# A change to a kernel

A Trainium2 kernel in raw Bass. Each change is traced through the code before it is run; then its result is given, and at the end why.

## The inputs

The reference program's inputs, by name, type and shape:

~~~text
L0_attn_a_x: float32 [8, 512, 128]
L0_attn_a_time_maa_x: float32 [128]
L0_attn_a_time_maa_w: float32 [128]
L0_attn_a_time_maa_k: float32 [128]
L0_attn_a_time_maa_v: float32 [128]
L0_attn_a_time_maa_r: float32 [128]
L0_attn_a_time_maa_g: float32 [128]
L0_attn_a_time_maa_w1: float32 [128, 160]
L0_attn_a_time_maa_w2: float32 [5, 32, 128]
L0_attn_a_time_decay: float32 [128]
L0_attn_a_time_decay_w1: float32 [128, 64]
L0_attn_a_time_decay_w2: float32 [64, 128]
L0_attn_a_time_faaaa: float32 [16, 8]
L0_attn_a_W_r: float32 [128, 128]
L0_attn_a_W_k: float32 [128, 128]
L0_attn_a_W_v: float32 [128, 128]
L0_attn_a_W_g: float32 [128, 128]
L0_attn_a_W_o: float32 [128, 128]
L0_attn_a_ln_gamma: float32 [128]
L0_attn_a_ln_beta: float32 [128]
L0_attn_b_Wq: float32 [128, 128]
L0_attn_b_Wk: float32 [128, 128]
L0_attn_b_Wv: float32 [128, 128]
L0_attn_b_Wo: float32 [128, 128]
L0_attn_b_Wqp: float32 [128, 128]
L0_attn_b_Wkp: float32 [128, 128]
L0_attn_b_lambda_raw: float32 [16]
L0_ffn_router_w: float32 [8, 128]
L0_ffn_w1: float32 [8, 256, 128]
L0_ffn_w2: float32 [8, 128, 256]
~~~

## The kernel

This version passes the check below. Parts that the changes do not touch are left out, as marked.

~~~python
from contextlib import ExitStack
import numpy as np
import concourse.bass as bass
from concourse import mybir
ALU = mybir.AluOpType
ACT = mybir.ActivationFunctionType
F32 = mybir.dt.float32
F32R = mybir.dt.float32r
BF16 = mybir.dt.bfloat16
AX_X = mybir.AxisListType.X
P = 128
NB = 8
# ... lines 13 to 18 left out
NE = 8
# ... lines 20 to 23 left out
HC = 2
# ... lines 25 to 124 left out
        self.engine, self.order, self.start, self.each, self.n = engine, order, call * each, each, 0
# ... lines 126 to 177 left out
def rwkv_phase(nc, rows, loads, following, rest):
# ... lines 179 to 185 left out
    with ExitStack() as ctx:
# ... lines 187 to 190 left out
        def sem(name):
            return ctx.enter_context(nc.semaphore(f"rwkv_{name}"))
# ... lines 193 to 200 left out
        xT = sb("xT", [P, T + 1])
# ... lines 202 to 232 left out
        ps_t = ps_p[1]
        prepared = sem("prepared")
        turned = sem("turned")
        xT_ready = sem("xT_ready")
# ... lines 237 to 266 left out
        def _(pe):
            mm = nc.tensor.matmul
            def turn(b, first):
# ... lines 270 to 272 left out
                for t in range(TC):
                    last = nc.tensor.transpose(ps_t[:, t * P:(t + 1) * P], norm.xn[:, t * P:(t + 1) * P], ident[:])
                last.then_inc(turned, 1)
            def product(b, s, n, first, start, width, moving):
# ... lines 277 to 283 left out
                mm(out[0:width, :], w[0:moving.shape[0], start:start + width], moving, start=True,
# ... lines 285 to 289 left out
            def term(b, s, f, first):
# ... lines 291 to 296 left out
                mm(ps_m[(f + s) % 2][:], w[rows, W_LORA2 + f * P:W_LORA2 + (f + 1) * P], src[rows, :],
# ... lines 298 to 314 left out
            def spread_v(b, s, n, first):
# ... lines 316 to 322 left out
                mm(ps_v[n % 2][:], takes, v_high[rows, s, :], start=True, stop=False)
                mm(ps_v[n % 2][:], takes, v_low[rows, s, :], start=False, stop=True).then_inc(vj_done, 1)
            def sum_k(b, half, first):
# ... lines 326 to 328 left out
                for q in range(4):
                    last = mm(ps_y[32 * q:32 * q + 32, :], sel[:, 32 * half:32 * half + 32],
                              rs[:, 4 * half + q, :], start=(half == 0), stop=False)
                last.then_inc(sum_done, 1)
            def add_bonus(b):
                pe.wait_ge(y_order, b * STEPS + BONUS)
                for q in range(4):
                    last = mm(ps_y[32 * q:32 * q + 32, :], ident[:, 32 * q:32 * q + 32], bonus[:], start=False, stop=True)
                last.then_inc(sum_done, 1)
            def sum_ruk(b):
                pe.wait_ge(ruk_ready, b + 1)
                pe.wait_ge(added, b + 1)
                mm(ps_s[:], sel[:, SUM_HEAD:SUM_HEAD + P], ruk[:], start=True, stop=True).then_inc(s_done, 1)
            def centre(b):
                pe.wait_ge(y_copied, b + 1)
                mm(ps_y[:], sel[:, CENTRE:CENTRE + P], y[:], start=True, stop=True).then_inc(s_done, 1)
            def variance(b):
                pe.wait_ge(square_ready, b + 1)
                mm(ps_s[:], sel[:, MEAN_HEAD:MEAN_HEAD + P], square[:], start=True, stop=True).then_inc(s_done, 1)
            def output(b):
                pe.wait_ge(y_order, b * STEPS + GATED)
                for t in range(TC):
                    last = mm(ps_s[:, t * P:(t + 1) * P], z[:, t * P:(t + 1) * P], w[:, W_O:W_O + P],
# ... lines 352 to 402 left out
        def _(act):
# ... lines 404 to 409 left out
            def front(b, s, slot, first=False):
                p = lambda n: ps_p[n % 2]
                if slot == 0:
# ... lines 413 to 415 left out
                    fn(xT[:, 1:T + 1], ps_t[:], ACT.Copy).then_inc(xT_ready, 1)
# ... lines 417 to 483 left out
        def _(pool):
            tt = nc.gpsimd.tensor_tensor
            def front(b, s, slot, first=False):
                if 2 <= slot < 7:
# ... lines 488 to 492 left out
                    tt(xf[:, (f + s) % 2, :], mixed[:, (f + s) % 2, :], xT[:, 1:T + 1], ALU.add).then_inc(xf_ready, 1)
# ... lines 494 to 520 left out
        def _(v):
            tt, ts, stt = nc.vector.tensor_tensor, nc.vector.tensor_scalar, nc.vector.scalar_tensor_tensor
            nc.vector.memset(xT[:, 0:1], 0.0)
# ... lines 524 to 528 left out
            def front(b, s, slot, first=False):
                p = lambda n: ps_p[n % 2]
                if slot == 0:
                    v.wait_ge(xT_ready, b + 1)
                    tt(xx[:], xT[:, 0:T], ps_t[:], ALU.subtract).then_inc(xx_ready, 1)
                    v.wait_ge(xx_ready, b * 2 + 1)
                    stt(xxx[:], xx[:], col[:, MAA_X:MAA_X + 1], xT[:, 1:T + 1], ALU.mult, ALU.add).then_inc(xx_ready, 1)
# ... lines 536 to 608 left out
def attention_stage(nc, x, ident, minus_half, started, loads, norm, following, soft_flat, value_flat, parts_flat, again,
# ... lines 610 to 617 left out
    FULL = 7 * T
# ... lines 619 to 641 left out
    with ExitStack() as ctx:
# ... lines 643 to 646 left out
        def sem(name):
            return ctx.enter_context(nc.semaphore(f"attn_{name}"))
# ... lines 649 to 675 left out
        xT = [flat_probs[:, 2 * FULL + s * T:2 * FULL + (s + 1) * T] for s in range(2)]
        ps_p, ps_q = ps("ps_p", [P, 2, T]), ps("ps_q", [P, 2, T])
        ps_t, ps_v = ps("ps_t", [P, T]), ps("ps_v", [P, T])
        ps_o, ps_f = ps("ps_o", [P, T]), ps("ps_f", [P, T])
        ps_g, ps_h = [ps_p[:, 0, :], ps_p[:, 1, :], ps_t[:]], [ps_q[:, 0, :], ps_q[:, 1, :], ps_v[:]]
        prepared, zeroed, filled = sem("prepared"), sem("zeroed"), sem("filled")
        LAMBDA_READY, COLUMNS_READY, CAST = 1, 2, 3
        turned, xT_ready = sem("turned"), sem("xT_ready")
# ... lines 684 to 801 left out
        def _(pe):
            mm = nc.tensor.matmul
# ... lines 804 to 806 left out
            def turn(n):
                pe.wait_ge(norm.normed, n + 1)
                if n >= 1:
                    pe.wait_ge(xT_ready, n)
                for t in range(TC):
                    last = nc.tensor.transpose(ps_t[:, t * P:(t + 1) * P], norm.xn[:, t * P:(t + 1) * P], ident[:])
                last.then_inc(turned, 1)
            def phases(n):
                pe.wait_ge(xT_ready, n + 1)
                if n >= 1:
                    pe.wait_ge(tanh_done, n)
                for s, at in enumerate((W_QP, W_KP)):
                    last = mm(ps_p[:, s, :], w[:, at:at + P], xT[n % 2], start=True, stop=True)
                last.then_inc(phase_done, 1)
            def queries_and_keys(n):
                if n >= 1:
                    pe.wait_ge(q_copied, n)
                for s, at in enumerate((W_Q, W_K)):
                    last = mm(ps_q[:, s, :], w[:, at:at + P], xT[n % 2], start=True, stop=True)
                last.then_inc(qk_done, 1)
            def values(n):
                if n >= 1:
                    pe.wait_ge(v_copied, n)
                for t in range(TC):
                    last = mm(ps_v[:, t * P:(t + 1) * P], xT[n % 2][:, t * P:(t + 1) * P], w[:, W_V:W_V + P],
                              start=True, stop=True)
                last.then_inc(v_done, 1)
            def mean(name, b):
# ... lines 835 to 837 left out
                mm(ps_f[:], mean_head[:], soft[:, s, :], start=True, stop=True).then_inc(f_done, 1)
            def scores_for_maximum(u, m):
# ... lines 840 to 849 left out
                def score(m, i, **flags):
                    t, h, _ = MAXIMA[m]
                    return mm(tiles(m)[:, i, :], stack[0][q][0:ROWS, h + i, t * P:(t + 1) * P],
                              stack[1][q][0:ROWS, h + i, 0:(t + 1) * P], **flags)
                def close(m, i):
                    t = MAXIMA[m][0]
                    return mm(tiles(m)[:, i, t * P:(t + 1) * P], ident_b[:], mask[:], start=False, stop=True)
                if part == 0:
                    free(m)
                    mm(tiles(m), ident_b[:], mask[:].unsqueeze(1).broadcast_to([P, 4, P]), start=True, stop=False)
# ... lines 860 to 885 left out
            def scores(b, q, k):
# ... lines 887 to 890 left out
                def tile(at, h, j):
                    width = T - j * P
                    return mm(ps_h[n % 3][:, at:at + width], stack[1][q][:, h, j * P:(j + 1) * P],
# ... lines 894 to 906 left out
            def weigh_values(b, g, j):
# ... lines 908 to 913 left out
                for hh in range(4):
                    last = mm(ps_o[32 * hh:32 * hh + 32, j * P:T], v_ones[:, b % 2, j, 4 * g + hh, :],
# ... lines 916 to 930 left out
            def project(b):
                use("FW", b)
                for t in range(TC):
                    last = mm(ps_f[:, t * P:(t + 1) * P], oT[:, t * P:(t + 1) * P], w[:, W_O:W_O + P],
# ... lines 935 to 1002 left out
        def _(act):
            fn = nc.scalar.activation
            def turned_copy(n):
# ... lines 1006 to 1008 left out
                fn(xT[n % 2], ps_t[:], ACT.Copy).then_inc(xT_ready, 1)
# ... lines 1010 to 1091 left out
            def round_weights(n):
                _, w1_cols, w2_cols = again.tiles
                w1_high, _, w2_high, _ = split
# ... lines 1095 to 1098 left out
                if n < 4:
                    cols = slice(n * T, (n + 1) * T)
                    fn(w1_high[:, cols], w1_cols[:, cols], ACT.Copy).then_inc(high_ready[0], 1)
# ... lines 1102 to 1279 left out
        def _(v):
# ... lines 1281 to 1329 left out
            def split_weights(n):
                _, w1_cols, w2_cols = again.tiles
                w1_high, w1_low, w2_high, w2_low = split
                v.wait_ge(high_ready[0], 3 * NB + n + 1)
                if n < 4:
                    cols = slice(n * T, (n + 1) * T)
                    last = tt(w1_low[:, cols], w1_cols[:, cols], w1_high[:, cols].bitcast(F32), ALU.subtract)
# ... lines 1337 to 1454 left out
                scale_circle(1, s, 2)
            for k in range(-8, 0):
                features(2, k)
            for b in range(NB):
                for q in range(2):
                    for k in SLOTS:
                        u = b * 2 + q + 1
                        if u < 2 * NB:
                            take(u, maxima_at(k))
                        between(b, q, k)
            normalise("E1", LAST)
            add_output(LAST)
def moe_phase(nc, phase, rows, loads, norm, ready=None, following=None, output=None):
    x, ident, minus_half, codes, started = rows.x, rows.ident, rows.minus_half, rows.codes, rows.started
    HT = HC * T
    GATE_STEPS = 16
    EARLY = 4
    PIECES = 4
    PIECE = NE * HC * P // PIECES
    WEIGHED_AT = {3: [0], 4: [1, 2], 5: [3, 4]}
    WHEN = {
        1: dict(stats=(0, 0), scale=(0, 0), turn=(0, 1), copies=(0, 1), route=(0, 2), gates=[(0, 2 + n) for n in range(5)],
                fold=(0, 7)),
        2: dict(stats=(0, 1), scale=(0, 2), turn=(0, 3), copies=(0, 4), route=(1, 0), gates=[(1, n) for n in range(5)],
                fold=(1, 5)),
        3: dict(stats=(1, 0), scale=(1, 1), turn=(1, 2), copies=(1, 3), route=(1, 6),
                gates=[(1, 6), (1, 7), (2, 0), (2, 1), (2, 2)], fold=(2, 3)),
    }
    for later in range(4, NB):
        c = later - 2
        WHEN[later] = dict(stats=(c, 0), scale=(c, 1), turn=(c, 2), copies=(c, 3), route=(c, 4),
                           gates=[(c, 5), (c, 6), (c, 7), (c + 1, 0), (c + 1, 1)], fold=(c + 1, 2))
    OUT_SLOT, ADD_SLOT = 5, 6
    def due(stage, b, e):
        return [c for c in WHEN if WHEN[c][stage] == (b, e)]
    def gates_due(b, e):
        return [(c, n) for c in WHEN for n, place in enumerate(WHEN[c]["gates"]) if place == (b, e)]
    def sums_through(g):
        return g // NE * (NE - 1) + g % NE
    with ExitStack() as ctx:
        def sb(name, shape, dt=F32):
            return ctx.enter_context(nc.sbuf_tensor(f"{phase}_{name}", shape, dt))
        def ps(name, shape=(P, 512), dt=F32):
            return ctx.enter_context(nc.psum_tensor(f"{phase}_{name}", list(shape), dt))
        def sem(name):
            return ctx.enter_context(nc.semaphore(f"{phase}_{name}"))
        scratch = [nc.dram_tensor(f"{phase}_gates{s}", (NE * TC, P), F32, kind="Internal").ap() for s in range(2)]
        router, w1_cols, w2_cols = loads.tiles
        if ready is None:
            w1_high, w1_low = (sb(name, [P, NE * HC * P], F32R)[:] for name in ("w1_high", "w1_low"))
            w2_high, w2_low = (sb(name, [P, NE * C], F32R)[:] for name in ("w2_high", "w2_low"))
        else:
            w1_high, w1_low, w2_high, w2_low = ready
        xT = sb("xT", [P, T])
        x_high = sb("x_high", [P, 3, T], F32R)
        x_low = sb("x_low", [P, 3, T], F32R)
        logits = sb("logits", [P, TC, NE])
        code = sb("code", [P, TC, NE])
        first = sb("first", [P, TC, NE])
        second = sb("second", [P, TC, NE])
        rest = sb("rest", [P, TC, NE])
        top = sb("top", [P, 4, TC])
        gap = sb("gap_of_two", [P, TC])
        tanh_gap = sb("tanh_gap", [P, TC])
        share = sb("share", [P, 2, TC])
        gate = sb("gate", [P, NE, TC])
        gate_rows = sb("gate_rows", [NE * TC, P])
        gate_all = sb("gate_all", [P, 2, NE, T])
        hidden = sb("hidden", [P, 2, HT])
        hidden_high = sb("hidden_high", [P, 2, T], F32R)
        hidden_low = sb("hidden_low", [P, 2, T], F32R)
        early_y = sb("early_y", [P, EARLY, T])
        gated = sb("gated", [P, 3, T])
        total = sb("total", [P, 2, T])
        ps_t = ps("ps_t")
        ps_r = ps("ps_r")
        ps_h = [[ps(f"ps_h{s}{k}") for k in range(HC)] for s in range(2)]
        ps_y = [ps(f"ps_y{s}") for s in range(2)]
        if ready is None:
            rounded, split = sem("rounded"), sem("split")
# ... lines 1535 to 1541 stand in the diff
        gate_turned = sem("gate_turned")
        gate_rows_ready = sem("gate_rows_ready")
        gate_kept = sem("gate_kept")
        gate_landed = [[sem(f"gate_landed{s}{half}") for half in range(2)] for s in range(2)]
        up_done = sem("up_done")
        gelu_done = sem("gelu_done")
        down_done = sem("down_done")
        gated_ready = sem("gated_ready")
        summed = sem("summed")
        out_turned = sem("out_turned")
        added = sem("added")
        def w1_piece(n):
            return slice(n * PIECE, (n + 1) * PIECE)
        def w2_first_halves(n):
            half = slice(n * NE // 2, (n + 1) * NE // 2)
            return (w2_cols[:].rearrange("p (e k c) -> p e k c", e=NE, k=HC)[:, half, 0, :],
                    w2_high.rearrange("p (e c) -> p e c", e=NE)[:, half, :],
                    w2_low.rearrange("p (e c) -> p e c", e=NE)[:, half, :])
        block = ctx.enter_context(nc.Block())
        @block.sync
        def _(sp):
            def store(b):
                out, stored = output
                sp.wait_ge(added, b + 1)
                batch = slice(b * T, (b + 1) * T)
                sp.dma_start(out[:, batch], x[:, batch]).then_inc(stored, 16)
            for c in range(NB):
                sp.wait_ge(gate_rows_ready, c + 1)
                sp.dma_start(scratch[c % 2], gate_rows[:]).then_inc(gate_kept, 16)
                sp.wait_ge(gate_kept, 16 * (c + 1))
                if c >= 2:
                    sp.wait_ge(gated_ready, NE * (c - 1))
                for e in range(NE):
                    row = scratch[c % 2][e * TC:(e + 1) * TC, :].rearrange("t p -> (t p)")
                    sp.dma_start(gate_all[:, c % 2, e, :], row.partition_broadcast(P)).then_inc(gate_landed[c % 2][e // 4], 16)
                if output is not None and c >= 3:
                    store(c - 3)
            if output is not None:
                for b in range(NB - 3, NB):
                    store(b)
                sp.wait_ge(output[1], 16 * NB)
        @block.tensor
        def _(pe):
            mm = nc.tensor.matmul
            def turn(c):
# ... lines 1587 to 1599 stand in the diff
                    last = mm(ps_r[:, t * NE:(t + 1) * NE], xT[:, t * P:(t + 1) * P], router[:], start=True, stop=True)
                last.then_inc(logits_done, 1)
            def fold(c):
                pe.wait_ge(gate_order, (c + 1) * GATE_STEPS)
                nc.tensor.transpose(ps_r[0:NE * TC, P:2 * P], gate[:].rearrange("p e t -> p (e t)"),
                                    ident[:]).then_inc(gate_turned, 1)
# ... lines 1606 to 1612 stand in the diff
                    if g >= 2:
                        pe.wait_ge(gelu_done, (g - 2) * HC + k + 1)
# ... lines 1615 to 1622 stand in the diff
                    pe.wait_ge(y_kept, g - 1)
                elif g >= 2:
                    pe.wait_ge(gated_ready, g - 1)
                first, second = slice(e * C, (e + 1) * C), slice((e * HC + 1) * C, (e * HC + 2) * C)
                pe.wait_ge(gelu_done, g * HC + 2)
                mm(ps_y[s][:], w2_cols[:, second], hidden[:, s, T:], start=True, stop=False)
                pe.wait_ge(low_ready, g + 1)
                if ready is None and g in (0, NE // 2):
                    pe.wait_ge(split, W2_STEP[g // (NE // 2)])
                mm(ps_y[s][:], w2_low[:, first], hidden_high[:, s, :], start=False, stop=False)
                mm(ps_y[s][:], w2_high[:, first], hidden_high[:, s, :], start=False, stop=False)
                mm(ps_y[s][:], w2_high[:, first], hidden_low[:, s, :], start=False, stop=True).then_inc(down_done, 1)
# ... lines 1635 to 1640 stand in the diff
                    last = nc.tensor.transpose(ps_t[:, t * P:(t + 1) * P], total[:, b % 2, t * P:(t + 1) * P], ident[:])
# ... lines 1642 to 1649 stand in the diff
                    g = b * NE + e
                    for c in due("turn", b, e):
                        turn(c)
                    for c in due("route", b, e):
                        route(c)
                    for c in due("fold", b, e):
                        fold(c)
                    if e == OUT_SLOT and b >= 1:
                        turn_out(b - 1)
                    if g + 2 < NB * NE:
                        up(g + 2)
                    if g == 0:
                        fold(0)
                    down(g)
            turn_out(NB - 1)
        @block.scalar
        def _(act):
            fn = nc.scalar.activation
            def copies(c):
# ... lines 1669 to 1678 stand in the diff
            def copy_gate(c):
                act.wait_ge(gate_turned, c + 1)
                if c >= 1:
                    act.wait_ge(gate_kept, 16 * c)
                nc.scalar.copy(gate_rows[:], ps_r[0:NE * TC, P:2 * P]).then_inc(gate_rows_ready, 1)
            def gelu(g):
                s = g % 2
                if g >= 2:
                    act.wait_ge(down_done, g - 1)
                act.wait_ge(up_done, g * HC + 1)
                fn(hidden[:, s, 0:T], ps_h[s][0][:], ACT.Gelu)
                fn(hidden_high[:, s, :], ps_h[s][0][:], ACT.Gelu).then_inc(gelu_done, 1)
                act.wait_ge(up_done, g * HC + 2)
                fn(hidden[:, s, T:], ps_h[s][1][:], ACT.Gelu).then_inc(gelu_done, 1)
            def round_w1(n):
                nc.scalar.copy(w1_high[:, w1_piece(n)], w1_cols[:, w1_piece(n)]).then_inc(rounded, 1)
            def round_w2(n):
                source, high, _ = w2_first_halves(n)
                nc.scalar.copy(high, source).then_inc(rounded, 1)
            def keep_y(g):
                act.wait_ge(down_done, g + 1)
                nc.scalar.copy(early_y[:, g, :], ps_y[g % 2][:]).then_inc(y_kept, 1)
            nc.scalar.preload_act_table_set("gelu_and_others")
            copies(0)
            if ready is None:
                loads.wait(act)
                round_w1(0)
                round_w2(0)
                for n in range(1, PIECES):
                    round_w1(n)
                round_w2(1)
            for b in range(NB):
                for e in range(NE):
                    g = b * NE + e
                    gelu(g)
                    if g == 0:
                        halve_gap(0)
                    if g == 1:
                        copy_gate(0)
                    if 2 <= g < EARLY + 2:
                        keep_y(g - 2)
                    for c in due("copies", b, e):
                        copies(c)
                    for c, n in gates_due(b, e):
                        if n == 3:
                            halve_gap(c)
                    for c in due("fold", b, e):
                        copy_gate(c)
        @block.gpsimd
        def _(pool):
            for b in range(NB):
                for e in range(NE):
                    for c in due("stats", b, e):
                        norm.on_pool(pool, c)
            if following is not None:
                following.on_pool(pool, 0)
        @block.vector
        def _(v):
            tt, ts, tr = nc.vector.tensor_tensor, nc.vector.tensor_scalar, nc.vector.tensor_reduce
            stt = nc.vector.scalar_tensor_tensor
            wide = lambda column: column.unsqueeze(2).broadcast_to([P, TC, NE])
            codes_by_tile = codes[:].rearrange("p (t e) -> p t e", t=TC)
            def low_x(c):
                v.wait_ge(x_high_ready, c + 1)
                if c >= 3:
                    v.wait_ge(up_done, (c - 2) * NE * HC)
                tt(x_low[:, c % 3, :], ps_t[:], x_high[:, c % 3, :].bitcast(F32), ALU.subtract).then_inc(x_low_ready, 1)
            def scale(c):
                norm.scale(v, c, (transposed, c) if c else None)
            def gates(c, part):
                at = c * GATE_STEPS
                if part == 0:
                    v.wait_ge(logits_done, c + 1)
                    nc.vector.tensor_copy(logits[:], ps_r[:, 0:TC * NE]).then_inc(gate_order, 1)
                    v.wait_ge(gate_order, at + 1)
                    tr(top[:, 0, :], logits[:], AX_X, ALU.max).then_inc(gate_order, 1)
                    v.wait_ge(gate_order, at + 2)
                    tt(first[:], logits[:], wide(top[:, 0, :]), ALU.is_equal).then_inc(gate_order, 1)
                if part == 1:
                    v.wait_ge(gate_order, at + 3)
# ... lines 1759 to 1811 left out
            def add(b):
                v.wait_ge(out_turned, b + 1)
                rows_of = x[:, b * T:(b + 1) * T]
                tt(rows_of, rows_of, ps_t[:], ALU.add).then_inc(added, 1)
            def split_w1(n):
                v.wait_ge(rounded, W1_STEP[n])
                cols = w1_piece(n)
                tt(w1_low[:, cols], w1_cols[:, cols], w1_high[:, cols].bitcast(F32), ALU.subtract).then_inc(split, 1)
# ... lines 1820 to 1928 left out
~~~

## The check

Each version is built for the chip and then run in the instruction-level simulator with its race detector on. The run must end, and the outputs must be finite and agree with the reference within bounds. A version can fail by a data race, a semaphore race, a deadlock, NaN or inf, wrong values, a read of memory that it has not written, or a refusal by the build. The simulator fills memory that was never written with NaN and refuses most reads of bytes that still belong to an earlier tile. The race detector takes semaphore waits and drains, with what follows from them, as order. Queue order serves between TensorE's matmuls and transposes, except in the row-tile case below; on another engine it does not order a compute instruction's write after an earlier compute instruction's read, whatever the distance. It also counts as data races, when nothing orders them, two engines on one PSUM bank and 32-partition quadrant, reads included; two matmuls from different row tiles of one tiling mode into one bank and quadrant; and two Pool instructions in which different Q7 cores both read or both write the same 16 partitions, the cores being counted from each operand's start partition. A wait on an engine's compute instruction covers its earlier compute instructions. Most reads of SBUF or PSUM bytes last written under another tensor's name are refused, padding included.

## Change 1, to the kernel above

~~~diff
--- before.py
+++ after.py
@@ -1535,7 +1535,7 @@
         W1_STEP, W2_STEP = (1, 3, 4, 5), (2, 6)
         low_ready, y_kept = sem("low_ready"), sem("y_kept")
         transposed = sem("transposed")
-        x_high_ready, x_low_ready = sem("x_high_ready"), sem("x_low_ready")
+        x_high_ready, x_low_ready, xT_ready = sem("x_high_ready"), sem("x_low_ready"), sem("xT_ready")
         logits_done = sem("logits_done")
         gate_order = sem("gate_order")
         tanh_ready = sem("tanh_ready")
@@ -1587,13 +1587,14 @@
                 pe.wait_ge(norm.normed, c + 1)
                 if c >= 1:
                     pe.wait_ge(x_low_ready, c)
+                    pe.wait_ge(xT_ready, c)
                 if c >= 4:
                     pe.wait_ge(added, c - 3)
                 for t in range(TC):
                     last = nc.tensor.transpose(ps_t[:, t * P:(t + 1) * P], norm.xn[:, t * P:(t + 1) * P], ident[:])
                 last.then_inc(transposed, 1)
             def route(c):
-                pe.wait_ge(x_high_ready, c + 1)
+                pe.wait_ge(xT_ready, c + 1)
                 if c >= 1:
                     pe.wait_ge(gate_rows_ready, c)
                 for t in range(TC):
@@ -1606,7 +1607,7 @@
             def up(g):
                 c, e = g // NE, g % NE
                 if e == 0:
-                    pe.wait_ge(x_low_ready, c + 1)
+                    pe.wait_ge(x_high_ready, c + 1)
                 if ready is None and c == 0 and e % 2 == 0:
                     pe.wait_ge(split, W1_STEP[e // 2])
                 for k in range(HC):
@@ -1615,8 +1616,10 @@
                     cols = slice((e * HC + k) * P, (e * HC + k + 1) * P)
                     out = ps_h[g % 2][k]
                     mm(out[:], w1_high[:, cols], x_high[:, c % 3, :], start=True, stop=False)
-                    mm(out[:], w1_high[:, cols], x_low[:, c % 3, :], start=False, stop=False)
-                    mm(out[:], w1_low[:, cols], x_high[:, c % 3, :], start=False, stop=True).then_inc(up_done, 1)
+                    mm(out[:], w1_low[:, cols], x_high[:, c % 3, :], start=False, stop=False)
+                    if e == 0 and k == 0:
+                        pe.wait_ge(x_low_ready, c + 1)
+                    mm(out[:], w1_high[:, cols], x_low[:, c % 3, :], start=False, stop=True).then_inc(up_done, 1)
             def down(g):
                 e, s = g % NE, g % 2
                 if 2 <= g < EARLY + 2:
@@ -1635,6 +1638,7 @@
             def turn_out(b):
                 pe.wait_ge(summed, (b + 1) * (NE - 1))
                 pe.wait_ge(x_low_ready, min(b + 3, NB - 1) + 1)
+                pe.wait_ge(xT_ready, min(b + 3, NB - 1) + 1)
                 if b >= 1:
                     pe.wait_ge(added, b)
                 for t in range(TC):
@@ -1642,8 +1646,8 @@
                 last.then_inc(out_turned, 1)
             turn(0)
             loads.wait(pe)
+            up(0)
             route(0)
-            up(0)
             up(1)
             for b in range(NB):
                 for e in range(NE):
@@ -1669,10 +1673,15 @@
                 act.wait_ge(transposed, c + 1)
                 if c >= 1:
                     act.wait_ge(logits_done, c)
-                nc.scalar.copy(xT[:], ps_t[:])
                 if c >= 3:
                     act.wait_ge(up_done, (c - 2) * NE * HC)
-                nc.scalar.copy(x_high[:, c % 3, :], ps_t[:]).then_inc(x_high_ready, 1)
+                if c == 0:
+                    nc.scalar.copy(x_high[:, c % 3, :], ps_t[:]).then_inc(x_high_ready, 1)
+                    act.wait_ge(x_low_ready, c + 1)
+                    nc.scalar.copy(xT[:], ps_t[:]).then_inc(xT_ready, 1)
+                else:
+                    nc.scalar.copy(xT[:], ps_t[:]).then_inc(xT_ready, 1)
+                    nc.scalar.copy(x_high[:, c % 3, :], ps_t[:]).then_inc(x_high_ready, 1)
             def halve_gap(c):
                 act.wait_ge(gate_order, c * GATE_STEPS + 9)
                 fn(tanh_gap[:], gap[:], ACT.Tanh, scale=0.5).then_inc(tanh_ready, 1)
~~~

### Trace

1. The hunks, all in `moe_phase`.
- Hunk 1: adds semaphore `xT_ready`, named `f"{phase}_xT_ready"`.
- Hunk 2: `turn(c)` gains `pe.wait_ge(xT_ready, c)` for c ≥ 1; `route(c)` waits on `xT_ready` ≥ c+1 in place of `x_high_ready`. Touches `ps_t`, `xT`, `ps_r`.
- Hunk 3: `up(g)` at e == 0 waits on `x_high_ready` ≥ c+1 in place of `x_low_ready`.
- Hunk 4: the last two matmuls of `up` swap; `x_low_ready` ≥ c+1 is awaited before the `x_low` matmul at e == 0, k == 0; `up_done` moves to that matmul. Touches `ps_h`, `w1_low`, `x_low`.
- Hunk 5: `turn_out(b)` gains a wait on `xT_ready` ≥ min(b+3, 7)+1.
- Hunk 6: the PE prologue becomes turn(0), up(0), route(0), up(1).
- Hunk 7: `copies(0)` copies `x_high` first, waits `x_low_ready` ≥ 1, then copies `xT`; for c ≥ 1 `xT` is copied first. `xT_ready` rides on the `xT` copy.

2. Bank of `ps_t`, shape (128, 512) fp32, 2048 bytes a partition, one whole bank. The Trainium skill, "PSUM — Partial Sum Buffer", states that two engines on one bank and quadrant collide even when both read. Do ScalarE and VectorE overlap there?
- c = 0: ACT reads for `x_high`, increments `x_high_ready` to 1. `low_x(0)` waits for 1, reads `ps_t`, increments `x_low_ready` to 1. The second ACT read stands behind `act.wait_ge(x_low_ready, c + 1)`. All three reads are chained.
- c = 1, 4, 7: `x_high_ready` is on the second ACT copy, and a wait on it covers the `xT` copy before it. `low_x(c)` follows both.
- The next writer, `turn(1)`, waits `x_low_ready` ≥ 1 and `xT_ready` ≥ 1, the latter being the last reader of batch 0.
- `turn_out(0)` waits both semaphores ≥ 4; `turn_out(4)` to `turn_out(7)` wait ≥ 8. `xT_ready` takes one increment per `copies(c)`, c = 0 to 7, from one engine, so 8 is reached and each value has one source.
- `add(b)` follows `out_turned`; `turn(c)` for c ≥ 4 still waits `added` ≥ c−3.
No unordered pair remains on this bank.

3. `xT`, shape [128, T]. Writer under that name: the ACT copy; first reader: `route(0)`, behind `xT_ready` ≥ 1. The overwrite in `copies(c)` waits `logits_done` ≥ c, incremented by the last matmul of `route(c−1)`. Both directions are ordered.

4. The wait `x_high_ready` left `route`. Did `up` lean on it? `up(8c)` now waits on it itself at e == 0. `x_low[:, c % 3, :]` is first read at e == 0, k == 0, directly behind the new wait; k = 1 and e = 1 to 7 come later in the PE stream, after that wait has passed. Slots: c = 0→0, 4→1, 7→1. Overwrite of slot 0 at c = 3 waits `up_done` ≥ (3−2)·8·2 = 16, the last increment of `up(7)`, on both ACT and DVE. `up_done` is still on the final matmul of each group, two per g. The Trainium skill, "TensorE: Matmul & The Clock Gate", states that matmuls start and finish in program order, so that increment covers the two before it.

5. The accumulation group. `start=True` stays on the first matmul and `stop=True` on the third; the terms high·high, low·high, high·low are the same three. The wait inside the group puts no other matmul into `ps_h[s][k]`, and `gelu` reads only after `up_done`. Only the fp32 summation order changes. Operands remain F32R pairs in SBUF with PSUM output. `w1_low` is read one matmul earlier, still behind `pe.wait_ge(split, W1_STEP[e // 2])`.

6. Cycle in the prologue? ACT order: `copies(0)`, then when `ready is None` `round_w1(0)`, `round_w2(0)`, three more `round_w1`, `round_w2(1)`, then `gelu(0)`. `copies(0)` now blocks on `x_low_ready` ≥ 1 before any `rounded` increment. On DVE, `split_w1(n)` opens with `v.wait_ge(rounded, W1_STEP[n])`, W1_STEP[0] = 1. If the vector stream issues `split_w1(0)` before `low_x(0)`, DVE waits for `rounded` ≥ 1, ACT waits for `x_low_ready` ≥ 1, and neither moves. If `low_x(0)` comes first, it needs only `x_high_ready` ≥ 1, which ACT has given. The vector main sequence stands in lines 1820 to 1928, which are left out; the printed lines do not show this cycle or exclude it.

7. Second prologue question: `up(0)` now precedes `route(0)`. `up(0)` waits on `x_high_ready` 1, `split` ≥ 1 (when `ready is None`) and `x_low_ready` 1. A cycle needs DVE to issue `gates(0, 0)`, with `v.wait_ge(logits_done, 1)`, ahead of `split_w1(0)` or `low_x(0)`. The same omitted lines decide. With a good order the chain runs: turn(0) → `x_high` copy → `low_x(0)` → `xT` copy → `round_w1(0)` → `split_w1(0)` → rest of `up(0)` → `route(0)` → `up(1)`. With `ready is None`, `up(0)` waits for `split` before its first matmul, so it sits behind the `xT` copy; `xT_ready` is then already 1 for `route(0)`. On the ACT side `gelu(0)` waits `up_done` ≥ 1 and 2, which now arrive earlier in the PE stream, and `halve_gap(0)` needs `gate_order` ≥ 9, which follows `route(0)`, itself not dependent on `gelu(0)`.

8. Cycles in the steady loop, from the new PE waits.
- `turn(1)` at (b, e) = (0, 1) needs `copies(0)`, done in the prologue.
- `turn(2)` at (0, 3) needs `xT_ready` ≥ 2 from `copies(1)`, issued after `gelu(1)` and `copy_gate(0)`; it waited on `x_low_ready` ≥ 2 already, which follows the `x_high` copy of `copies(1)` and so the `xT` copy.
- In general, for c ≥ 1, `x_low_ready` ≥ c+1 implies `xT_ready` ≥ c+1. So `turn(4)` (value 4), `turn(7)` (value 7) and every `turn_out` (4, 5, 6, 7, 8, 8, 8, 8) gain no new dependence.
- `route(c)` waits for an earlier ACT instruction than before: `route(1)` at (0, 2) value 2, `route(4)` at (2, 4) value 5, `route(7)` at (5, 4) value 8.
- `up(8)` is issued at g = 6, `up(56)` at g = 54; the `x_low_ready` wait only moved two matmuls later, and `x_high_ready` is implied by it.
The loop adds no edge that was not already implied.

9. Effect of the earlier `route(c)` release. It may now run while ACT copies `x_high` out of `ps_t`. `route` reads `xT` and `router` in SBUF and writes `ps_r`, a separate (128, 512) tensor and bank, so the two do not meet. `gate_rows_ready` ≥ c still guards `ps_r` against `copy_gate(c−1)`. The wait on `up_done` now stands before the `xT` copy of c ≥ 3: `copies(3)` at (1, 3) needs 16, from `up(7)` issued at g = 5, long before `route(3)` at (1, 6); `copies(7)` at (5, 3) needs 80, from `up(39)` issued at g = 37, ahead of `turn(7)` at g = 42.

10. Build. One semaphore is added per call of `moe_phase`; the Trainium skill, "Trainium Kernel Development and Optimization", gives 256 per NeuronCore. The total in use cannot be formed from the printed lines. No tensor grows, and no printed `sem` call in this function repeats the name.

11. Weighing. The printed lines show no fault that is certain. The one open risk is a prologue deadlock, possible only if the omitted vector sequence puts `split_w1(0)` ahead of `low_x(0)`, or `gates(0, 0)` ahead of either. The riskiest new access is the late ACT read of `ps_t` in `copies(0)`, closed against DVE by `act.wait_ge(x_low_ready, c + 1)` and against `turn(1)` by `pe.wait_ge(xT_ready, c)`. The version is expected to pass, with a deadlock as the likeliest failure otherwise.

Verdict before the run: it passes the check (chance of passing: 77 in 100).

### Result

The version passed the check.

## Why change 1 passed

A near version failed with a data race:

~~~text
PsumBankConflict: PSUM bank conflict (core 0): DVE READ(moe0_ps_t) and the earlier Activation READ(moe0_ps_t) both use PSUM bank 0, partitions 0-31, and nothing orders them: the earlier instruction is Activation instruction #155 and engine DVE is only synchronized with Activation instructions through #154.
Prior Instruction I-3522 : ACT TensorCopy out=[dt.float32@moe0_xT_set:[[512, 128], [1, 512]]] in=[dt.float32@moe0_ps_t_set:[[512, 128], [1, 512]]]  update:S[moe0_xT_ready]++1
[cut]
~~~

From that version to this one:

~~~diff
--- before.py
+++ after.py
@@ -1676,6 +1676,11 @@
                 if c >= 3:
                     act.wait_ge(up_done, (c - 2) * NE * HC)
-                nc.scalar.copy(x_high[:, c % 3, :], ps_t[:]).then_inc(x_high_ready, 1)
-                nc.scalar.copy(xT[:], ps_t[:]).then_inc(xT_ready, 1)
+                if c == 0:
+                    nc.scalar.copy(x_high[:, c % 3, :], ps_t[:]).then_inc(x_high_ready, 1)
+                    act.wait_ge(x_low_ready, c + 1)
+                    nc.scalar.copy(xT[:], ps_t[:]).then_inc(xT_ready, 1)
+                else:
+                    nc.scalar.copy(xT[:], ps_t[:]).then_inc(xT_ready, 1)
+                    nc.scalar.copy(x_high[:, c % 3, :], ps_t[:]).then_inc(x_high_ready, 1)
             def halve_gap(c):
                 act.wait_ge(gate_order, c * GATE_STEPS + 9)
~~~

The weakest point is `ps_t`, one PSUM bank of (128, 512) fp32, read by ScalarE in `copies(c)` and by VectorE in `low_x(c)`. The deciding rule comes from the Trainium skill, "PSUM — Partial Sum Buffer": two engines on one bank and quadrant collide, reads against reads included. The message agrees.

The near version copied `x_high` first and `xT` second for every c. `low_x(c)` waits for ScalarE only through `x_high_ready`, which covers ScalarE up to the `x_high` copy, so the `xT` copy that followed had no order against the VectorE read. The message shows this: the prior instruction I-3522 reads `moe0_ps_t`, writes `moe0_xT` and updates `moe0_xT_ready`; it is Activation instruction #155, while DVE is synchronized through #154. The DVE reader is cut from the message and is likely the subtract in `low_x`.

This version closes the pair in two ways. For c == 0, `act.wait_ge(x_low_ready, c + 1)` holds the `xT` copy until the VectorE read has completed. For c ≥ 1, the `xT` copy comes first, so the wait on `x_high_ready` covers both copies; the kernel before the change was protected by that same order. Since the `xT` copy is now the last reader of batch 0, `pe.wait_ge(xT_ready, c)` keeps `turn(1)` from overwriting the bank early. On a chip: not run.

The trace in hindsight. The forecast was right. Step 2 decided it by chaining the three reads of `ps_t` for c = 0 and naming the wait that the near version lacked. Steps 6 and 7 rested on the left-out vector sequence, and step 10 on a semaphore total that could not be formed. The result settles these doubts for the simulator: the run ended, so the prologue has no cycle between `x_low_ready`, `rounded`, `split` and `logits_done`, and the build accepted the added semaphore. It also shows that the reordered sum of step 5 stays within the bounds of the check.

To carry over. When two copies out of one PSUM bank are reordered on an engine, check that the wait another engine makes before reading that bank covers the last of them, or that the later copy waits for the other engine's read. Check also that the next writer of the bank waits for whichever reader is now last.
